# A change to a kernel

A Trainium2 kernel in raw Bass. Each change is traced through the code before it is run; then its result is given, and at the end why.

## The inputs

The reference program's inputs, by name, type and shape:

~~~text
x: float32 [4, 1024, 256]
ctx_1024: float32 [4, 77, 256]
fside_Bx16xSxS2_0: float32 [4, 16, 1024, 77]
L0_xattn_Wq: float32 [256, 256]
L0_xattn_bq: float32 [256]
L0_xattn_Wk: float32 [256, 256]
L0_xattn_bk: float32 [256]
L0_xattn_Wv: float32 [256, 256]
L0_xattn_bv: float32 [256]
L0_xattn_W1: float32 [256, 256]
L0_xattn_b1: float32 [256]
L0_xattn_W2: float32 [256, 256]
L0_xattn_b2: float32 [256]
L0_xattn_W3: float32 [256, 256]
L0_xattn_b3: float32 [256]
L0_xattn_gamma: float32 [1]
L1_xattn_wq: float32 [256, 1024]
L1_xattn_bq: float32 [1024]
L1_xattn_wk: float32 [256, 1024]
L1_xattn_bk: float32 [1024]
L1_xattn_wv: float32 [256, 1024]
L1_xattn_bv: float32 [1024]
L1_xattn_wo: float32 [1024, 256]
L1_xattn_bo: float32 [256]
L1_xattn_ln_g: float32 [256]
L1_xattn_ln_b: float32 [256]
~~~

## The kernel

This version passes the check below. Parts that the changes do not touch are left out, as marked.

~~~python
from contextlib import ExitStack
import concourse.bass as bass
from concourse import mybir
F32 = mybir.dt.float32
F32R = mybir.dt.float32r
ALU = mybir.AluOpType
ACT = mybir.ActivationFunctionType
AX = mybir.AxisListType
P = 128
NB, SEQ, D = 4, 1024, 256
KEYS, HEADS, DK = 77, 16, 64
DC = D // P
TILES = SEQ // P
GROUP = 4
GROUPS = TILES // GROUP
PAIRS = HEADS // 2
HK = HEADS * KEYS
HKP = -(-HK // P) * P
CH = HKP // P
PW = 2 * KEYS
AK = NB * KEYS
BANK = 512
SCORE_PAIRS = [(0, 3), (3, 6), (6, 8)]
SCORE_COLS = [(a * PW, b * PW) for a, b in SCORE_PAIRS]
PT_FILLS = [(0, 4), (4, 8), (8, 10)]
PT_BANK = [0, 1, 0]
HALVES = [(0, HEADS // 2), (HEADS // 2, HEADS)]
SLOTS = 4
YSLOTS = 4
VSTRIDE = P + PW
VWIDTH = P + PAIRS * VSTRIDE
SCALE = DK ** -0.5
EPS = 1e-6
VO_FILLS = CH // 2
VO_IN_STEP = [range(0, 3), range(3, VO_FILLS)]
assert SCALE == 0.125 and CH == PT_FILLS[-1][1]
C_BK0, C_BV0, C_BQ0, C_BQ1, C_BK1, C_BV1 = 0, 2, 4, 6, 14, 22
NCOLS = 30
R_BV0, R_B1, R_B2, R_B3, R_LNG, R_LNB = range(6)
def build(nc, x, xT, cT, fside, wq0, wk0T, wv0T, w1T, w2T, w3T, wqT, wk, wv, wo, cols, rows, bo, gamma, ident_in, out):
    x_v = x.rearrange("(b g i p) d -> p b g i d", b=NB, g=GROUPS, i=GROUP)
    xT_v = xT.rearrange("(c p) n -> p c n", p=P)
    f_v = fside.rearrange("(t p) n -> p t n", p=P)
    out_v = out.rearrange("(t p) n -> p t n", p=P)
    with ExitStack() as ctx:
        def sb(name, shape, dt=F32):
            return ctx.enter_context(nc.sbuf_tensor(name, shape, dt))
        def sem(name):
            return ctx.enter_context(nc.semaphore(name))
# ... lines 50 to 56 left out
        vvs_hi = sb("vvs_hi", [P, NB * BANK], F32R)
        vvs_lo = sb("vvs_lo", [P, NB * BANK], F32R)
        ln_gb = sb("ln_gb", [P, 2, D])
        ident = sb("ident", [P, P])
# ... lines 61 to 75 left out
        x1T_hi = sb("x1T_hi", [P, TILES, D], F32R)
        x1T_lo = sb("x1T_lo", [P, TILES, D], F32R)
        xrow = sb("xrow", [P, TILES * D])
        xT_sb = sb("xT_sb", [P, DC, SEQ])
        attn = sb("attn", [P, TILES * P])
        aT_hi = sb("aT_hi", [P, TILES, P], F32R)
        aT_lo = sb("aT_lo", [P, TILES, P], F32R)
        work = sb("work", [P, (YSLOTS + 4) * D])
        y = work[:, 0:YSLOTS * D].rearrange("p (s d) -> p s d", s=YSLOTS)
        th = work[:, YSLOTS * D:(YSLOTS + 2) * D].rearrange("p (s d) -> p s d", s=2)
        o_sb = work[:, (YSLOTS + 2) * D:(YSLOTS + 4) * D].rearrange("p (s d) -> p s d", s=2)
# ... lines 87 to 97 left out
        wv_sb = fs[:, DC * HEADS * DK:2 * DC * HEADS * DK].rearrange("p (c n) -> p c n", c=DC)
        w123 = xrow[:, 0:3 * DC * D].rearrange("p (w n) -> p w n", w=3)
        wsum = attn[:, 0:DC * D]
        wk0_sb = work[:, 0:DC * D].rearrange("p (c n) -> p c n", c=DC)
        wv0_sb = work[:, DC * D:2 * DC * D].rearrange("p (c n) -> p c n", c=DC)
        wq0_sb = work[:, 2 * DC * D:3 * DC * D].rearrange("p (c n) -> p c n", c=DC)
        vvs_raw = work[:, 3 * DC * D:3 * DC * D + BANK]
        kT0 = blk_v[:, 0:DC * AK].rearrange("p (c n) -> p c n", c=DC)
        vT0 = blk_v[:, DC * AK:2 * DC * AK].rearrange("p (c n) -> p c n", c=DC)
        cT_sb = rb1[:, 0:DC * AK].rearrange("p (c n) -> p c n", c=DC)
        bias_rows = blk_k[:, 0:4 * D].rearrange("p (r d) -> p r d", r=4)
        bq0_rep = rb1[:, DC * AK:DC * AK + DC * P].rearrange("p (c n) -> p c n", c=DC)
        ps = [ctx.enter_context(nc.psum_tensor(f"bank{i}", [P, BANK], F32)) for i in range(8)]
        S_BANK, T_BANK, O_BANK, E_BANK, X_BANK = ps[0:3], ps[3:5], ps[5], ps[6], ps[7]
        L0_BANK = [E_BANK, X_BANK]
        X1T_BANK = [O_BANK, T_BANK[1]]
        ld_ctx, ld_w0, ld_wkv, ld_w123, ld_vec, ld_w1 = (sem(f"ld_{n}") for n in ("ctx", "w0", "wkv", "w123", "vec", "w1"))
        f_loaded = [sem(f"f_loaded{i}") for i in range(SLOTS)]
        xT_loaded = sem("xT_loaded")
        x_loaded = [sem(f"x_loaded{g}") for g in range(GROUPS)]
        out_stored = [sem(f"out_stored{i}") for i in range(YSLOTS)]
        consts_set, wsum_ready, su_filled, su_act, su_dve = (sem(n) for n in ("consts_set", "wsum_ready", "su_filled", "su_act", "su_dve"))
        vvs_step, pads_set = sem("vvs_step"), sem("pads_set")
        vvs_chain, pool_chain = sem("vvs_chain"), sem("pool_chain")
        energy_filled, g_filled, rb_filled, attnT_filled = (sem(n) for n in ("energy_filled", "g_filled", "rb_filled", "attnT_filled"))
        l0_filled, x1T_filled, vo_filled = (sem(n) for n in ("l0_filled", "x1T_filled", "vo_filled"))
        scores_filled, pT_filled, out_filled = (sem(n) for n in ("scores_filled", "pT_filled", "out_filled"))
        blk_k_ready, g_hi_ready, exp0_done, aT_hi_ready = (sem(n) for n in ("blk_k_ready", "g_hi_ready", "exp0_done", "aT_hi_ready"))
        tanh_ready, x1T_hi_ready, vo_hi_ready, pT_hi_ready, exp_done = (sem(n) for n in ("tanh_ready", "x1T_hi_ready", "vo_hi_ready", "pT_hi_ready", "exp_done"))
        blk_v_ready, e_biased, negmax0_ready, rsum0_ready, g_lo_ready = (sem(n) for n in ("blk_v_ready", "e_biased", "negmax0_ready", "rsum0_ready", "g_lo_ready"))
        rb1_ready, aT_lo_ready, gated, x1T_lo_ready, vo_lo_ready = (sem(n) for n in ("rb1_ready", "aT_lo_ready", "gated", "x1T_lo_ready", "vo_lo_ready"))
        s_biased, negmax_ready, rsum_ready, pT_lo_ready = (sem(n) for n in ("s_biased", "negmax_ready", "rsum_ready", "pT_lo_ready"))
        y_summed, y_stats, y_meanvar, var_ready, y_normed = (sem(n) for n in ("y_summed", "y_stats", "y_meanvar", "var_ready", "y_normed"))
        attn_ready, x1_ready, f_biased, probs_ready = (sem(n) for n in ("attn_ready", "x1_ready", "f_biased", "probs_ready"))
        rstd_ready, y_scaled, y_final = (sem(n) for n in ("rstd_ready", "y_scaled", "y_final"))
        def f_slot(s, a=0, b=HK):
            return fs[:, (s % SLOTS) * HKP + a:(s % SLOTS) * HKP + b]
        SETUP = ([("kT0", i, "act") for i in range(DC)] + [("vT0", i, "dve") for i in range(DC)]
                 + [kv for j in range(PAIRS) for kv in (("kh", j, "act"), ("vh", j, "dve"))]
                 + [("m", i, "act") for i in range(DC)] + [("rb0", 0, "dve")] + [("vvs", b, "dve") for b in range(NB)])
        N_SETUP = len(SETUP)
        N_PADS_EARLY, N_PADS = 5, 9
        HEAD_WEIGHTS_USED = 2 * DC + 2 * PAIRS
        def evacuated(i):
            who = SETUP[i][2]
            return (su_act if who == "act" else su_dve), sum(w == who for _, _, w in SETUP[:i + 1])
        block = ctx.enter_context(nc.Block())
        @block.sync
        def _(sp):
            def load_xT(b):
                sp.dma_start(xT_sb[:, :, :], xT_v[:, :, bass.ds(b * SEQ, SEQ)]).then_inc(xT_loaded, 16)
            def load_x(b, g):
                sp.dma_start(xrow[:, g * GROUP * D:(g + 1) * GROUP * D].rearrange("p (i d) -> p i d", i=GROUP),
                             x_v[:, bass.ds(b, 1), g, :, :].rearrange("p b i d -> p (b i) d")).then_inc(x_loaded[g], 16)
            def load_f(b, s):
                sp.dma_start(f_slot(s), f_v[:, bass.ds(b * TILES + s, 1), :].rearrange("p t n -> p (t n)")).then_inc(f_loaded[s % SLOTS], 16)
            def store(b, s):
                sp.wait_ge(y_final, b * TILES + s + 1)
                sp.dma_start(out_v[:, bass.ds(b * TILES + s, 1), :].rearrange("p t n -> p (t n)"),
                             y[:, s % YSLOTS, :]).then_inc(out_stored[s % YSLOTS], 16)
            def batch(b, first, last):
                if not first:
                    store(b - 1, 5)
                    store(b - 1, 6)
                    sp.wait_ge(y_summed, b * TILES)
                    load_x(b, 1)
                    store(b - 1, 7)
                for s in range(TILES):
                    if s >= 2:
                        sp.wait_ge(pT_filled, 3 * (b * TILES + s - 1))
                        if s + 2 < TILES:
                            load_f(b, s + 2)
                        elif not last:
                            load_f(b + 1, s + 2 - TILES)
                    elif s + 2 < TILES:
                        if not first:
                            sp.wait_ge(pT_filled, 3 * (b * TILES + s - 1))
                        load_f(b, s + 2)
                    if s == 0 and not last:
                        sp.wait_ge(energy_filled, GROUPS * (b + 1))
                        load_xT(b + 1)
                    if s >= 3:
                        store(b, s - 3)
                    if s == 6 and not last:
                        sp.wait_ge(y_summed, b * TILES + 4)
                        load_x(b + 1, 0)
# ... lines 184 to 209 left out
        def _(pe):
            mm = nc.tensor.matmul
            def three_pass(dst, a_hi, a_lo, b_hi, b_lo, start, stop):
                mm(dst, a_hi, b_hi, start=start, stop=False)
                mm(dst, a_hi, b_lo, start=False, stop=False)
                return mm(dst, a_lo, b_hi, start=False, stop=stop)
            def setup():
                pe.wait_ge(ld_ctx, 16)
                pe.wait_ge(ld_w0, 48)
                for i, (what, n, _) in enumerate(SETUP):
# ... lines 220 to 231 left out
                    for c in range(DC):
# ... lines 233 to 237 left out
                        elif what == "kh":
                            ins = mm(dst[:, 0:AK], wk_sb[:, c, n * P:(n + 1) * P], cT_sb[:, c, :], start=first, stop=last)
                        elif what == "vh":
                            ins = mm(dst[:, 0:AK], wv_sb[:, c, n * P:(n + 1) * P], cT_sb[:, c, :], start=first, stop=last)
                        elif what == "m":
                            ins = mm(dst[:, 0:AK], wq0_sb[:, c, n * P:(n + 1) * P], kT0[:, c, :], start=first, stop=last)
                        elif what == "rb0":
                            ins = mm(dst[:, 0:AK], bq0_rep[:, c, :], kT0[:, c, :], start=first, stop=last)
                        elif what == "vvs":
                            ins = mm(dst[0:KEYS, 0:D], cT_sb[:, c, n * KEYS:(n + 1) * KEYS], wv0_sb[:, c, :], start=first, stop=last)
                    if what == "vvs":
                        for c in range(DC):
                            ins = mm(dst[0:KEYS, D:2 * D], vT0[:, c, n * KEYS:(n + 1) * KEYS], wsum[:, c * D:(c + 1) * D],
                                     start=c == 0, stop=c == DC - 1)
                    ins.then_inc(su_filled, 1)
            def energy(b, g, prev):
                if prev:
                    pe.wait_ge(gated, b * TILES - 1 + g)
                for i in range(GROUP):
                    for c in range(DC):
                        ins = mm(L0_BANK[g][:, i * P:(i + 1) * P], xT_sb[:, c, (g * GROUP + i) * P:(g * GROUP + i + 1) * P],
                                 m_all[:, c, bass.ds(b * KEYS, P)], start=c == 0, stop=c == DC - 1)
                ins.then_inc(energy_filled, 1)
            def g_fill(b, n, prev):
                c, k = n // 3, n % 3
                if c == 0 and prev:
                    pe.wait_ge(s_biased, 3 * b * TILES - 2 + k)
                elif c:
                    pe.wait_ge(g_lo_ready, b * 6 + n - 2)
                a, e = SCORE_PAIRS[k]
                for pr in range(a, e):
                    ins = mm(S_BANK[k][:, (pr - a) * PW:(pr - a + 1) * PW], wqT_sb[:, pr, c * P:(c + 1) * P],
                             blk_k[:, pr * PW:(pr + 1) * PW], start=True, stop=True)
                ins.then_inc(g_filled, 1)
            def rb_fill(b, k):
                pe.wait_ge(g_lo_ready, b * 6 + 4 + k)
                a, e = SCORE_PAIRS[k]
                for pr in range(a, e):
                    ins = mm(S_BANK[k][:, (pr - a) * PW:(pr - a + 1) * PW], bq_rep[:, pr, :],
                             blk_k[:, pr * PW:(pr + 1) * PW], start=True, stop=True)
                ins.then_inc(rb_filled, 1)
            def attnT(b, g):
                pe.wait_ge(e_biased, b * GROUPS + g + 1)
                pe.wait_ge(attn_ready, b * GROUPS + g + 1)
                for i in range(GROUP):
                    ins = nc.tensor.transpose(L0_BANK[g][:, i * P:(i + 1) * P], attn[:, (g * GROUP + i) * P:(g * GROUP + i + 1) * P], ident[:, :])
                ins.then_inc(attnT_filled, 1)
            def l0_out(b, i):
                if i < 2:
                    pe.wait_ge(aT_lo_ready, b * GROUPS + i + 1)
                else:
                    pe.wait_ge(gated, b * TILES + i - 1)
                v = bass.ds(b * BANK, BANK)
                three_pass(L0_BANK[i % 2][:, :], aT_hi[:, i, :], aT_lo[:, i, :], vvs_hi[:, v], vvs_lo[:, v], True, True).then_inc(l0_filled, 1)
            def x1T(b, i, prev):
                pe.wait_ge(x1_ready, b * TILES + i + 1)
                if i >= 2:
                    pe.wait_ge(x1T_lo_ready, b * TILES + i - 1)
                elif prev and i == 0:
                    pe.wait_ge(y_summed, b * TILES)
                elif prev:
                    pe.wait_ge(pT_lo_ready, 3 * b * TILES - 1)
                for c in range(DC):
                    ins = nc.tensor.transpose(X1T_BANK[i % 2][:, c * P:(c + 1) * P], xrow[:, i * D + c * P:i * D + (c + 1) * P], ident[:, :])
                ins.then_inc(x1T_filled, 1)
            def vo_fill(b, n, prev):
                if n == 0:
                    pe.wait_ge(blk_v_ready, b + 1)
                    if prev:
                        pe.wait_ge(pT_lo_ready, 3 * b * TILES)
                elif n == 1:
                    pe.wait_ge(x1T_lo_ready, (b + 1) * TILES)
                else:
                    pe.wait_ge(vo_lo_ready, b * VO_FILLS + n - 1)
                for half in range(2):
                    c = 2 * n + half
                    dst = T_BANK[n % 2][:, half * D:(half + 1) * D]
                    pairs = [pr for pr in range(PAIRS) if pr * PW < (c + 1) * P and (pr + 1) * PW > c * P]
                    for pr in pairs:
                        at = P + pr * VSTRIDE + c * P - pr * PW
                        ins = mm(dst, blk_v[:, at:at + P], wo_sb[:, pr, :], start=pr == pairs[0], stop=c > 0 and pr == pairs[-1])
                    if c == 0:
                        ins = mm(dst, sel_h0[:, :], bo_sb[:, :], start=False, stop=True)
                ins.then_inc(vo_filled, 1)
            def scores(b, s, k, first_tile_of_batch):
                if k == 0:
                    pe.wait_ge(x1T_lo_ready, b * TILES + s + 1)
                if first_tile_of_batch:
                    pe.wait_ge(rb1_ready, 3 * b + k + 1)
                    if k == 0:
                        pe.wait_ge(g_lo_ready, (b + 1) * 6)
                else:
                    pe.wait_ge(s_biased, 3 * (b * TILES + s) - 2 + k)
                a, e = SCORE_COLS[k]
                for c in range(DC):
                    ins = three_pass(S_BANK[k][:, 0:e - a], x1T_hi[:, s, c * P:(c + 1) * P], x1T_lo[:, s, c * P:(c + 1) * P],
                                     g_hi[:, c, a:e], g_lo[:, c, a:e], c == 0, c == DC - 1)
                ins.then_inc(scores_filled, 1)
            def pT(b, s, k):
                at = 3 * (b * TILES + s)
                if k < 2:
                    pe.wait_ge(probs_ready, 2 * (b * TILES + s) + k + 1)
                if k == 2:
                    pe.wait_ge(pT_lo_ready, at + 1)
                elif s == 0 and k == 0:
                    pe.wait_ge(vo_lo_ready, (b + 1) * VO_FILLS)
                elif s > 0:
                    pe.wait_ge(pT_lo_ready, at - (0 if k == 0 else 1))
                c0, c1 = PT_FILLS[k]
                for c in range(c0, c1):
# ... lines 348 to 350 left out
            def pv(b, s, k):
                pe.wait_ge(pT_lo_ready, 3 * (b * TILES + s) + k + 1)
                if k == 0 and s == 0:
                    pe.wait_ge(x1T_lo_ready, (b + 1) * TILES)
                elif k == 0:
                    pe.wait_ge(y_summed, b * TILES + s)
                c0, c1 = PT_FILLS[k]
                for c in range(c0, c1):
                    ins = three_pass(O_BANK[:, 0:D], pt_hi[:, c, :], pt_lo[:, c, :], vo_hi[:, c, :], vo_lo[:, c, :], c == 0, c == CH - 1)
                if k == 2:
                    ins.then_inc(out_filled, 1)
            def head(b, prev, cur):
                if cur:
                    pe.wait_ge(xT_loaded, 16 * (b + 1))
                    energy(b, 0, prev)
                    energy(b, 1, prev)
                if prev:
                    pT(b - 1, 6, 0)
                    pT(b - 1, 6, 1)
                if cur:
                    pe.wait_ge(blk_k_ready, b + 1)
                    for n in range(3):
                        g_fill(b, n, prev)
                if prev:
                    pT(b - 1, 6, 2)
                if cur:
                    for n in range(3, 6):
                        g_fill(b, n, prev)
                if prev:
                    for k in range(3):
                        pv(b - 1, 6, k)
                if cur:
                    attnT(b, 0)
                if prev:
                    pT(b - 1, 7, 0)
                    pT(b - 1, 7, 1)
                if cur:
                    rb_fill(b, 0)
                    rb_fill(b, 1)
                if prev:
                    pT(b - 1, 7, 2)
                if cur:
                    rb_fill(b, 2)
                    attnT(b, 1)
                if prev:
                    for k in range(3):
                        pv(b - 1, 7, k)
                if cur:
                    for i in range(TILES):
                        l0_out(b, i)
                        if i:
                            x1T(b, i - 1, prev)
                    x1T(b, TILES - 1, prev)
            def batch(b, prev):
                head(b, prev, True)
                for s in range(TILES):
                    if s < 2:
                        for k in range(3):
                            scores(b, s, k, s == 0)
                        for n in VO_IN_STEP[s]:
                            vo_fill(b, n, prev)
                        continue
                    pT(b, s - 2, 0)
                    scores(b, s, 0, False)
                    pT(b, s - 2, 1)
                    scores(b, s, 1, False)
                    pT(b, s - 2, 2)
                    pv(b, s - 2, 0)
                    scores(b, s, 2, False)
                    pv(b, s - 2, 1)
                    pv(b, s - 2, 2)
# ... lines 422 to 433 left out
        def _(act):
            copy = nc.scalar.copy
            act.dma_start(ident[:, :], ident_in).then_inc(ld_vec, 16)
            act.dma_start(cols_sb[:, :], cols).then_inc(ld_vec, 16)
            act.dma_start(small[:, 0:1], gamma.partition_broadcast(P)).then_inc(ld_vec, 16)
            act.dma_start(bias_rows, rows[R_BV0:R_B3 + 1, :].partition_broadcast(P)).then_inc(ld_vec, 16)
            act.dma_start(ln_gb[:, :, :], rows[R_LNG:R_LNB + 1, :].partition_broadcast(P)).then_inc(ld_vec, 16)
            act.dma_start(bo_sb[:, :], bo).then_inc(ld_vec, 16)
            def setup():
                act.wait_ge(ld_vec, 96)
                for c in range(DC):
                    ins = copy(bq0_rep[:, c, :], cols_sb[:, C_BQ0 + c:C_BQ0 + c + 1].broadcast_to([P, P]))
                ins.then_inc(consts_set, 1)
                for pr in range(PAIRS):
                    copy(bq_rep[:, pr, :], cols_sb[:, C_BQ1 + pr:C_BQ1 + pr + 1].broadcast_to([P, P]))
                act.wait_ge(pads_set, N_PADS_EARLY)
                for i, (what, n, who) in enumerate(SETUP):
                    src = ps[i % 8][:, 0:AK]
                    if what == "vvs":
                        act.wait_ge(vvs_step, 3 * n + 1)
                        copy(vvs_hi[0:KEYS, n * BANK:(n + 1) * BANK], vvs_raw[0:KEYS, :]).then_inc(vvs_step, 1)
                        continue
                    if who != "act":
                        continue
                    act.wait_ge(su_filled, i + 1)
                    if what == "kT0":
                        ins = nc.scalar.activation(kT0[:, n, :], src, ACT.Identity, bias=cols_sb[:, C_BK0 + n:C_BK0 + n + 1])
                    elif what == "kh":
                        if n == 0:
                            act.wait_ge(wsum_ready, 1)
                        ins = nc.scalar.activation(kh_all[:, n, :], src, ACT.Identity, bias=bk8[:, n:n + 1], scale=SCALE)
                    else:
                        ins = copy(m_all[:, n, 0:AK], src)
                    ins.then_inc(su_act, 1)
            def blk_k_copy(b, prev):
                if prev:
                    act.wait_ge(rb_filled, 3 * b)
                view = blk_k[:, :].rearrange("p (r n) -> p r n", r=PAIRS)
                copy(view[0:DK, :, 0:KEYS], kh_all[0:DK, :, bass.ds(b * KEYS, KEYS)])
                copy(view[DK:P, :, KEYS:PW], kh_all[DK:P, :, bass.ds(b * KEYS, KEYS)]).then_inc(blk_k_ready, 1)
            def g_split(b, n):
                c, k = n // 3, n % 3
                a, e = SCORE_COLS[k]
                act.wait_ge(g_filled, b * 6 + n + 1)
                copy(g_hi[:, c, a:e], S_BANK[k][:, 0:e - a]).then_inc(g_hi_ready, 1)
            def vo_split(b, n):
                act.wait_ge(vo_filled, b * VO_FILLS + n + 1)
                copy(vo_hi[:, 2 * n:2 * n + 2, :].rearrange("p c n -> p (c n)"), T_BANK[n % 2][:, :]).then_inc(vo_hi_ready, 1)
            def exp0(b, g):
                act.wait_ge(negmax0_ready, b * GROUPS + g + 1)
                for i in range(g * GROUP, (g + 1) * GROUP):
                    e = attn[:, i * P:i * P + KEYS]
                    ins = nc.scalar.activation(e, e, ACT.Exp, bias=negmax0[:, i:i + 1], accum_out=sums0[:, i:i + 1])
                ins.then_inc(exp0_done, 1)
            def aT_split(b, g):
                act.wait_ge(attnT_filled, b * GROUPS + g + 1)
                copy(aT_hi[:, g * GROUP:(g + 1) * GROUP, :].rearrange("p i n -> p (i n)"), L0_BANK[g][:, :]).then_inc(aT_hi_ready, 1)
            def tanh(b, i):
                act.wait_ge(l0_filled, b * TILES + i + 1)
                nc.scalar.activation(th[:, i % 2, :], L0_BANK[i % 2][:, D:2 * D], ACT.Tanh, scale=0.5).then_inc(tanh_ready, 1)
            def x1T_split(b, i):
                act.wait_ge(x1T_filled, b * TILES + i + 1)
                copy(x1T_hi[:, i, :], X1T_BANK[i % 2][:, 0:D]).then_inc(x1T_hi_ready, 1)
            def pT_split(b, s, k):
                c0, c1 = PT_FILLS[k]
                act.wait_ge(pT_filled, 3 * (b * TILES + s) + k + 1)
                copy(pt_hi[:, c0:c1, :].rearrange("p c n -> p (c n)"), T_BANK[PT_BANK[k]][:, 0:(c1 - c0) * P]).then_inc(pT_hi_ready, 1)
            def exp(b, s, h0, h1):
                if h0 == 0:
                    act.wait_ge(negmax_ready, b * TILES + s + 1)
                for h in range(h0, h1):
                    e = f_slot(s, h * KEYS, (h + 1) * KEYS)
                    ins = nc.scalar.activation(e, e, ACT.Exp, bias=negmax[:, s % 2, h:h + 1], accum_out=sums[:, s % 2, h:h + 1])
                    if h + 1 in (HALVES[0][1], HALVES[1][1]):
                        ins.then_inc(exp_done, 1)
            def head(b, prev, cur):
                if cur:
                    blk_k_copy(b, prev)
                if prev:
                    pT_split(b - 1, 6, 0)
                    pT_split(b - 1, 6, 1)
                    exp(b - 1, 7, 0, 2)
                if cur:
                    for n in range(3):
                        g_split(b, n)
                if prev:
                    pT_split(b - 1, 6, 2)
                if cur:
                    exp0(b, 0)
                    for n in range(3, 6):
                        g_split(b, n)
                if prev:
                    exp(b - 1, 7, 2, 16)
                if cur:
                    exp0(b, 1)
                    aT_split(b, 0)
                if prev:
                    for k in range(3):
                        pT_split(b - 1, 7, k)
                if cur:
                    aT_split(b, 1)
                    for i in range(TILES):
                        tanh(b, i)
                        if i:
                            x1T_split(b, i - 1)
                    x1T_split(b, TILES - 1)
            def batch(b, prev):
                head(b, prev, True)
                for s in range(TILES):
                    if s == 0:
                        for n in VO_IN_STEP[0]:
                            vo_split(b, n)
                        continue
                    if s == 1:
                        exp(b, 0, 0, HALVES[0][1])
                        for n in VO_IN_STEP[1]:
                            vo_split(b, n)
                        exp(b, 0, HALVES[1][0], HEADS)
                        continue
                    pT_split(b, s - 2, 0)
                    exp(b, s - 1, 0, 2)
                    pT_split(b, s - 2, 1)
                    exp(b, s - 1, 2, 5)
                    pT_split(b, s - 2, 2)
                    exp(b, s - 1, 5, HEADS)
            setup()
            act.wait_ge(su_dve, 2 * DC // 2 + PAIRS)
            act.wait_ge(pads_set, N_PADS)
            batch(0, False)
            with act.Fori(1, NB) as b:
# ... lines 564 to 566 left out
        def _(dve):
            v = nc.vector
            def setup():
# ... lines 570 to 581 left out
                for i, (what, n, who) in enumerate(SETUP):
# ... lines 583 to 592 left out
                    else:
# ... lines 594 to 600 left out
                        v.tensor_tensor(vvs_lo[0:KEYS, n * BANK:(n + 1) * BANK], vvs_raw[0:KEYS, :],
                                        vvs_hi[0:KEYS, n * BANK:(n + 1) * BANK], ALU.subtract).then_inc(vvs_step, 1)
                        continue
                    ins.then_inc(su_dve, 1)
            def blk_v_copy(b, prev):
                if prev:
                    dve.wait_ge(vo_filled, b * VO_FILLS)
                view = blk_v[:, P:].rearrange("p (r n) -> p r n", r=PAIRS)
                v.tensor_copy(view[0:DK, :, 0:KEYS], vh_all[0:DK, :, bass.ds(b * KEYS, KEYS)])
                v.tensor_copy(view[DK:P, :, KEYS:PW], vh_all[DK:P, :, bass.ds(b * KEYS, KEYS)]).then_inc(blk_v_ready, 1)
            def energy(b, g):
                e = attn[:, g * GROUP * P:(g + 1) * GROUP * P].rearrange("p (i n) -> p i n", i=GROUP)[:, :, 0:KEYS]
                dve.wait_ge(energy_filled, b * GROUPS + g + 1)
                v.tensor_tensor(e, L0_BANK[g][:, :].rearrange("p (i n) -> p i n", i=GROUP)[:, :, 0:KEYS],
                                rb0[:, bass.ds(b * KEYS, KEYS)].unsqueeze(1).broadcast_to([P, GROUP, KEYS]), ALU.add).then_inc(e_biased, 1)
                dve.wait_ge(e_biased, b * GROUPS + g + 1)
                v.tensor_reduce(negmax0[:, g * GROUP:(g + 1) * GROUP], e, AX.X, ALU.max, negate=True).then_inc(negmax0_ready, 1)
            def rsum0_of(b, g):
                dve.wait_ge(exp0_done, b * GROUPS + g + 1)
                v.reciprocal(rsum0[:, g * GROUP:(g + 1) * GROUP], sums0[:, g * GROUP:(g + 1) * GROUP]).then_inc(rsum0_ready, 1)
            def g_split(b, n):
                c, k = n // 3, n % 3
                a, e = SCORE_COLS[k]
                dve.wait_ge(g_hi_ready, b * 6 + n + 1)
                v.tensor_tensor(g_lo[:, c, a:e], S_BANK[k][:, 0:e - a], g_hi[:, c, a:e], ALU.subtract).then_inc(g_lo_ready, 1)
            def rb_copy(b, k, prev):
                a, e = SCORE_COLS[k]
                if k == 0 and prev:
                    dve.wait_ge(f_biased, b * TILES)
                dve.wait_ge(rb_filled, 3 * b + k + 1)
                v.tensor_scalar(rb1[:, a:e], S_BANK[k][:, 0:e - a], 0.5, None, ALU.mult).then_inc(rb1_ready, 1)
            def aT_split(b, g):
                dve.wait_ge(aT_hi_ready, b * GROUPS + g + 1)
                sl = slice(g * GROUP, (g + 1) * GROUP)
                v.tensor_tensor(aT_lo[:, sl, :].rearrange("p i n -> p (i n)"), L0_BANK[g][:, :],
                                aT_hi[:, sl, :].rearrange("p i n -> p (i n)"), ALU.subtract).then_inc(aT_lo_ready, 1)
            def gate(b, i, prev):
                dve.wait_ge(tanh_ready, b * TILES + i + 1)
                if i >= 2 or prev:
                    dve.wait_ge(x1_ready, b * TILES + i - 1)
                v.scalar_tensor_tensor(out=o_sb[:, i % 2, :], in0=th[:, i % 2, :], scalar=1.0, in1=L0_BANK[i % 2][:, 0:D],
                                       op0=ALU.add, op1=ALU.mult).then_inc(gated, 1)
            def x1T_split(b, i):
                dve.wait_ge(x1T_hi_ready, b * TILES + i + 1)
                v.tensor_tensor(x1T_lo[:, i, :], X1T_BANK[i % 2][:, 0:D], x1T_hi[:, i, :], ALU.subtract).then_inc(x1T_lo_ready, 1)
            def vo_split(b, n):
                dve.wait_ge(vo_hi_ready, b * VO_FILLS + n + 1)
                v.tensor_tensor(vo_lo[:, 2 * n:2 * n + 2, :].rearrange("p c n -> p (c n)"), T_BANK[n % 2][:, :],
                                vo_hi[:, 2 * n:2 * n + 2, :].rearrange("p c n -> p (c n)"), ALU.subtract).then_inc(vo_lo_ready, 1)
            def s_bias(b, s, k):
                a, e = SCORE_COLS[k]
                if k == 0:
                    dve.wait_ge(f_biased, b * TILES + s + 1)
                dve.wait_ge(scores_filled, 3 * (b * TILES + s) + k + 1)
                v.scalar_tensor_tensor(out=f_slot(s, a, e), in0=f_slot(s, a, e), scalar=2.0, in1=S_BANK[k][:, 0:e - a],
                                       op0=ALU.mult, op1=ALU.add).then_inc(s_biased, 1)
            def s_max(b, s):
                dve.wait_ge(s_biased, 3 * (b * TILES + s + 1))
                v.tensor_reduce(negmax[:, s % 2, :], f_slot(s).rearrange("p (h n) -> p h n", h=HEADS), AX.X, ALU.max,
                                negate=True).then_inc(negmax_ready, 1)
            def recip(b, s, half):
                h0, h1 = HALVES[half]
                dve.wait_ge(exp_done, 2 * (b * TILES + s) + half + 1)
                v.reciprocal(rsum[:, s % 2, h0:h1], sums[:, s % 2, h0:h1]).then_inc(rsum_ready, 1)
            def pT_split(b, s, k):
                c0, c1 = PT_FILLS[k]
                dve.wait_ge(pT_hi_ready, 3 * (b * TILES + s) + k + 1)
                v.tensor_tensor(pt_lo[:, c0:c1, :].rearrange("p c n -> p (c n)"), T_BANK[PT_BANK[k]][:, 0:(c1 - c0) * P],
                                pt_hi[:, c0:c1, :].rearrange("p c n -> p (c n)"), ALU.subtract).then_inc(pT_lo_ready, 1)
            def ln_stats(b, s, may_be_first):
                t = b * TILES + s
                if not (may_be_first and s < YSLOTS):
                    dve.wait_ge(out_stored[s % YSLOTS], 16 * (TILES // YSLOTS) * b + 16 * (s // YSLOTS))
                dve.wait_ge(out_filled, t + 1)
                yt = y[:, s % YSLOTS, :]
                v.tensor_tensor(yt, O_BANK[:, 0:D], xrow[:, s * D:(s + 1) * D], ALU.add).then_inc(y_summed, 1)
                dve.wait_ge(y_summed, t + 1)
                v.bn_stats(stats[:, :], yt).then_inc(y_stats, 1)
                dve.wait_ge(ld_vec, 96)
                dve.wait_ge(y_stats, t + 1)
                v.bn_aggr(meanvar[:, s % YSLOTS, :], stats[:, :]).then_inc(y_meanvar, 1)
                dve.wait_ge(y_meanvar, t + 1)
                v.tensor_scalar(var_eps[:, s % YSLOTS:s % YSLOTS + 1], meanvar[:, s % YSLOTS, 1:2], EPS, None, ALU.add).then_inc(var_ready, 1)
            def ln_norm(b, s):
                yt = y[:, s % YSLOTS, :]
                dve.wait_ge(rstd_ready, b * TILES + s + 1)
                v.tensor_scalar(yt, yt, meanvar[:, s % YSLOTS, 0:1], rstd[:, s % YSLOTS:s % YSLOTS + 1],
                                ALU.subtract, ALU.mult).then_inc(y_normed, 1)
            def head(b, prev, cur):
                if cur:
                    blk_v_copy(b, prev)
                    energy(b, 0)
                    energy(b, 1)
                if prev:
                    pT_split(b - 1, 6, 0)
                    pT_split(b - 1, 6, 1)
                    ln_norm(b - 1, 5)
                if cur:
                    for n in range(3):
                        g_split(b, n)
                if prev:
                    pT_split(b - 1, 6, 2)
                if cur:
                    rsum0_of(b, 0)
                    for n in range(3, 6):
                        g_split(b, n)
                if prev:
                    recip(b - 1, 7, 0)
                    ln_stats(b - 1, 6, False)
                    recip(b - 1, 7, 1)
                if cur:
                    rsum0_of(b, 1)
                    aT_split(b, 0)
                if prev:
                    ln_norm(b - 1, 6)
                    pT_split(b - 1, 7, 0)
                    pT_split(b - 1, 7, 1)
                if cur:
                    rb_copy(b, 0, prev)
                    rb_copy(b, 1, prev)
                if prev:
                    pT_split(b - 1, 7, 2)
                if cur:
                    rb_copy(b, 2, prev)
                    aT_split(b, 1)
                if prev:
                    ln_stats(b - 1, 7, False)
                if cur:
                    for i in range(TILES):
                        gate(b, i, prev)
                        if i:
                            x1T_split(b, i - 1)
                        if i == 1 and prev:
                            ln_norm(b - 1, 7)
                    x1T_split(b, TILES - 1)
                elif prev:
                    ln_norm(b - 1, 7)
            def batch(b, prev):
                head(b, prev, True)
                for s in range(TILES):
                    if s < 2:
                        for k in range(3):
                            s_bias(b, s, k)
                        s_max(b, s)
                        if s:
                            recip(b, 0, 0)
                        for n in VO_IN_STEP[s]:
                            vo_split(b, n)
                        if s:
                            recip(b, 0, 1)
                        continue
                    pT_split(b, s - 2, 0)
                    s_bias(b, s, 0)
                    pT_split(b, s - 2, 1)
                    if s > 2:
                        ln_norm(b, s - 3)
                    s_bias(b, s, 1)
                    pT_split(b, s - 2, 2)
                    recip(b, s - 1, 0)
                    s_bias(b, s, 2)
                    s_max(b, s)
                    recip(b, s - 1, 1)
                    ln_stats(b, s - 2, not prev)
# ... lines 764 to 772 left out
        def _(pool):
            g_ = nc.gpsimd
            def f_bias(b, s):
                pool.wait_ge(f_loaded[s % SLOTS], 16 * ((TILES // SLOTS) * b + s // SLOTS + 1))
                if s == 0:
                    pool.wait_ge(rb1_ready, 3 * (b + 1))
                g_.tensor_tensor(f_slot(s), f_slot(s), rb1[:, :], ALU.add).then_inc(f_biased, 1)
            def normalise(b, s, half):
                h0, h1 = HALVES[half]
                pool.wait_ge(rsum_ready, 2 * (b * TILES + s) + half + 1)
                p = f_slot(s, h0 * KEYS, h1 * KEYS).rearrange("p (h n) -> p h n", n=KEYS)
                g_.tensor_tensor(p, p, rsum[:, s % 2, h0:h1].unsqueeze(2).broadcast_to([P, h1 - h0, KEYS]), ALU.mult).then_inc(probs_ready, 1)
            def normalise0(b, g):
                pool.wait_ge(rsum0_ready, b * GROUPS + g + 1)
                e = attn[:, g * GROUP * P:(g + 1) * GROUP * P].rearrange("p (i n) -> p i n", i=GROUP)[:, :, 0:KEYS]
                g_.tensor_tensor(e, e, rsum0[:, g * GROUP:(g + 1) * GROUP].unsqueeze(2).broadcast_to([P, GROUP, KEYS]),
                                 ALU.mult).then_inc(attn_ready, 1)
            def x1(b, i):
                if i % GROUP == 0:
                    pool.wait_ge(x_loaded[i // GROUP], 16 * (b + 1))
                pool.wait_ge(gated, b * TILES + i + 1)
                xt = xrow[:, i * D:(i + 1) * D]
                g_.tensor_tensor(xt, xt, o_sb[:, i % 2, :], ALU.add).then_inc(x1_ready, 1)
            def rstd_of(b, s):
                pool.wait_ge(var_ready, b * TILES + s + 1)
                j = s % YSLOTS
                g_.tensor_tensor(rstd[:, j:j + 1], var_eps[:, j:j + 1], small[:, 1:2], ALU.pow).then_inc(rstd_ready, 1)
            def ln_affine(b, s):
                yt = y[:, s % YSLOTS, :]
                pool.wait_ge(y_normed, b * TILES + s + 1)
                g_.tensor_tensor(yt, yt, ln_gb[:, 0, :], ALU.mult).then_inc(y_scaled, 1)
                pool.wait_ge(y_scaled, b * TILES + s + 1)
                g_.tensor_tensor(yt, yt, ln_gb[:, 1, :], ALU.add).then_inc(y_final, 1)
            def head(b, prev, cur):
                if prev:
                    rstd_of(b - 1, 5)
                    ln_affine(b - 1, 5)
                if cur:
                    normalise0(b, 0)
                if prev:
                    normalise(b - 1, 7, 0)
                    rstd_of(b - 1, 6)
                    normalise(b - 1, 7, 1)
                if cur:
                    normalise0(b, 1)
                if prev:
                    ln_affine(b - 1, 6)
                    rstd_of(b - 1, 7)
                if cur:
                    for i in range(TILES):
                        x1(b, i)
                        if i == 1 and prev:
                            ln_affine(b - 1, 7)
                        if i == 3:
                            f_bias(b, 0)
                else:
                    ln_affine(b - 1, 7)
            def batch(b, prev):
                head(b, prev, True)
                for s in range(TILES):
                    if s > 2:
                        rstd_of(b, s - 3)
                    if s + 1 < TILES:
                        f_bias(b, s + 1)
                    if s > 2:
                        ln_affine(b, s - 3)
                    if s:
                        normalise(b, s - 1, 0)
                        normalise(b, s - 1, 1)
# ... lines 842 to 844 left out
            g_.memset(sel_h0[:, 0:KEYS], 1.0).then_inc(pads_set, 1)
            g_.memset(vvs_hi[:, :].bitcast(F32), 0.0).then_inc(pads_set, 1)
            g_.memset(vvs_lo[:, :].bitcast(F32), 0.0).then_inc(pads_set, 1)
            g_.memset(m_all[:, :, AK:], 0.0).then_inc(pads_set, 1)
            pool.wait_ge(su_filled, HEAD_WEIGHTS_USED)
# ... lines 850 to 859 left out
_OUT = (NB, SEQ, D)
def kernel(**inputs):
# ... lines 862 to 881 left out
    args = [nc.dram_tensor(k, v.shape, mybir.dt.from_np(v.dtype), kind="ExternalInput").ap() for k, v in arrays.items()]
    args.append(nc.dram_tensor("out_0", (NB * SEQ, D), F32, kind="ExternalOutput").ap())
# ... lines 884 to 887 left out
~~~

## The check

Each version is built for the chip and then run in the instruction-level simulator with its race detector on. The run must end, and the outputs must be finite and agree with the reference within bounds. A version can fail by a data race, a semaphore race, a deadlock, NaN or inf, wrong values, a read of memory that it has not written, or a refusal by the build. The simulator fills memory that was never written with NaN and refuses most reads of bytes that still belong to an earlier tile.

## Change 1, to the kernel above

~~~diff
--- before.py
+++ after.py
@@ -32,6 +32,7 @@
 SCALE = DK ** -0.5
 EPS = 1e-6
 VO_FILLS = CH // 2
+X1T_LAG = 2
 VO_IN_STEP = [range(0, 3), range(3, VO_FILLS)]
 assert SCALE == 0.125 and CH == PT_FILLS[-1][1]
 C_BK0, C_BV0, C_BQ0, C_BQ1, C_BK1, C_BV1 = 0, 2, 4, 6, 14, 22
@@ -110,7 +111,9 @@
         ps = [ctx.enter_context(nc.psum_tensor(f"bank{i}", [P, BANK], F32)) for i in range(8)]
         S_BANK, T_BANK, O_BANK, E_BANK, X_BANK = ps[0:3], ps[3:5], ps[5], ps[6], ps[7]
         L0_BANK = [E_BANK, X_BANK]
-        X1T_BANK = [O_BANK, T_BANK[1]]
+        GATE_BANK = [E_BANK, X_BANK, S_BANK[1], S_BANK[2]]
+        X1T_BANK = [O_BANK, T_BANK[1], S_BANK[0]]
+        NG, NX = len(GATE_BANK), len(X1T_BANK)
         ld_ctx, ld_w0, ld_wkv, ld_w123, ld_vec, ld_w1 = (sem(f"ld_{n}") for n in ("ctx", "w0", "wkv", "w123", "vec", "w1"))
         f_loaded = [sem(f"f_loaded{i}") for i in range(SLOTS)]
         xT_loaded = sem("xT_loaded")
@@ -252,7 +255,7 @@
                     ins.then_inc(su_filled, 1)
             def energy(b, g, prev):
                 if prev:
-                    pe.wait_ge(gated, b * TILES - 1 + g)
+                    pe.wait_ge(gated, b * TILES - NG + 1 + g)
                 for i in range(GROUP):
                     for c in range(DC):
                         ins = mm(L0_BANK[g][:, i * P:(i + 1) * P], xT_sb[:, c, (g * GROUP + i) * P:(g * GROUP + i + 1) * P],
@@ -283,22 +286,28 @@
                     ins = nc.tensor.transpose(L0_BANK[g][:, i * P:(i + 1) * P], attn[:, (g * GROUP + i) * P:(g * GROUP + i + 1) * P], ident[:, :])
                 ins.then_inc(attnT_filled, 1)
             def l0_out(b, i):
-                if i < 2:
-                    pe.wait_ge(aT_lo_ready, b * GROUPS + i + 1)
-                else:
-                    pe.wait_ge(gated, b * TILES + i - 1)
+                if i % GROUP == 0:
+                    pe.wait_ge(aT_lo_ready, b * GROUPS + i // GROUP + 1)
+                if i == 1:
+                    pe.wait_ge(aT_lo_ready, b * GROUPS + 2)
+                elif i in (2, 3):
+                    pe.wait_ge(rb1_ready, 3 * b + i)
+                elif i >= NG:
+                    pe.wait_ge(gated, b * TILES + i - NG + 1)
                 v = bass.ds(b * BANK, BANK)
-                three_pass(L0_BANK[i % 2][:, :], aT_hi[:, i, :], aT_lo[:, i, :], vvs_hi[:, v], vvs_lo[:, v], True, True).then_inc(l0_filled, 1)
+                three_pass(GATE_BANK[i % NG][:, :], aT_hi[:, i, :], aT_lo[:, i, :], vvs_hi[:, v], vvs_lo[:, v], True, True).then_inc(l0_filled, 1)
             def x1T(b, i, prev):
                 pe.wait_ge(x1_ready, b * TILES + i + 1)
-                if i >= 2:
-                    pe.wait_ge(x1T_lo_ready, b * TILES + i - 1)
+                if i >= NX:
+                    pe.wait_ge(x1T_lo_ready, b * TILES + i - NX + 1)
+                elif i == 2:
+                    pe.wait_ge(rb1_ready, 3 * b + 1)
                 elif prev and i == 0:
                     pe.wait_ge(y_summed, b * TILES)
                 elif prev:
                     pe.wait_ge(pT_lo_ready, 3 * b * TILES - 1)
                 for c in range(DC):
-                    ins = nc.tensor.transpose(X1T_BANK[i % 2][:, c * P:(c + 1) * P], xrow[:, i * D + c * P:i * D + (c + 1) * P], ident[:, :])
+                    ins = nc.tensor.transpose(X1T_BANK[i % NX][:, c * P:(c + 1) * P], xrow[:, i * D + c * P:i * D + (c + 1) * P], ident[:, :])
                 ins.then_inc(x1T_filled, 1)
             def vo_fill(b, n, prev):
                 if n == 0:
@@ -323,9 +332,11 @@
                 if k == 0:
                     pe.wait_ge(x1T_lo_ready, b * TILES + s + 1)
                 if first_tile_of_batch:
-                    pe.wait_ge(rb1_ready, 3 * b + k + 1)
                     if k == 0:
                         pe.wait_ge(g_lo_ready, (b + 1) * 6)
+                        pe.wait_ge(x1T_lo_ready, (b + 1) * TILES)
+                    else:
+                        pe.wait_ge(gated, (b + 1) * TILES)
                 else:
                     pe.wait_ge(s_biased, 3 * (b * TILES + s) - 2 + k)
                 a, e = SCORE_COLS[k]
@@ -396,11 +407,11 @@
                     for k in range(3):
                         pv(b - 1, 7, k)
                 if cur:
-                    for i in range(TILES):
-                        l0_out(b, i)
-                        if i:
-                            x1T(b, i - 1, prev)
-                    x1T(b, TILES - 1, prev)
+                    for i in range(TILES + X1T_LAG):
+                        if i < TILES:
+                            l0_out(b, i)
+                        if i >= X1T_LAG:
+                            x1T(b, i - X1T_LAG, prev)
             def batch(b, prev):
                 head(b, prev, True)
                 for s in range(TILES):
@@ -490,10 +501,10 @@
                 copy(aT_hi[:, g * GROUP:(g + 1) * GROUP, :].rearrange("p i n -> p (i n)"), L0_BANK[g][:, :]).then_inc(aT_hi_ready, 1)
             def tanh(b, i):
                 act.wait_ge(l0_filled, b * TILES + i + 1)
-                nc.scalar.activation(th[:, i % 2, :], L0_BANK[i % 2][:, D:2 * D], ACT.Tanh, scale=0.5).then_inc(tanh_ready, 1)
+                nc.scalar.activation(th[:, i % 2, :], GATE_BANK[i % NG][:, D:2 * D], ACT.Tanh, scale=0.5).then_inc(tanh_ready, 1)
             def x1T_split(b, i):
                 act.wait_ge(x1T_filled, b * TILES + i + 1)
-                copy(x1T_hi[:, i, :], X1T_BANK[i % 2][:, 0:D]).then_inc(x1T_hi_ready, 1)
+                copy(x1T_hi[:, i, :], X1T_BANK[i % NX][:, 0:D]).then_inc(x1T_hi_ready, 1)
             def pT_split(b, s, k):
                 c0, c1 = PT_FILLS[k]
                 act.wait_ge(pT_filled, 3 * (b * TILES + s) + k + 1)
@@ -510,33 +521,34 @@
                 if cur:
                     blk_k_copy(b, prev)
                 if prev:
+                    exp(b - 1, 7, 0, 7)
                     pT_split(b - 1, 6, 0)
                     pT_split(b - 1, 6, 1)
-                    exp(b - 1, 7, 0, 2)
                 if cur:
                     for n in range(3):
                         g_split(b, n)
                 if prev:
                     pT_split(b - 1, 6, 2)
-                if cur:
-                    exp0(b, 0)
+                    exp(b - 1, 7, 7, 10)
+                if cur:
                     for n in range(3, 6):
                         g_split(b, n)
-                if prev:
-                    exp(b - 1, 7, 2, 16)
-                if cur:
+                    exp0(b, 0)
+                if prev:
+                    exp(b - 1, 7, 10, 16)
+                if cur:
+                    aT_split(b, 0)
                     exp0(b, 1)
-                    aT_split(b, 0)
                 if prev:
                     for k in range(3):
                         pT_split(b - 1, 7, k)
                 if cur:
                     aT_split(b, 1)
-                    for i in range(TILES):
-                        tanh(b, i)
-                        if i:
-                            x1T_split(b, i - 1)
-                    x1T_split(b, TILES - 1)
+                    for i in range(TILES + X1T_LAG):
+                        if i < TILES:
+                            tanh(b, i)
+                        if i >= X1T_LAG:
+                            x1T_split(b, i - X1T_LAG)
             def batch(b, prev):
                 head(b, prev, True)
                 for s in range(TILES):
@@ -638,11 +650,11 @@
                 dve.wait_ge(tanh_ready, b * TILES + i + 1)
                 if i >= 2 or prev:
                     dve.wait_ge(x1_ready, b * TILES + i - 1)
-                v.scalar_tensor_tensor(out=o_sb[:, i % 2, :], in0=th[:, i % 2, :], scalar=1.0, in1=L0_BANK[i % 2][:, 0:D],
+                v.scalar_tensor_tensor(out=o_sb[:, i % 2, :], in0=th[:, i % 2, :], scalar=1.0, in1=GATE_BANK[i % NG][:, 0:D],
                                        op0=ALU.add, op1=ALU.mult).then_inc(gated, 1)
             def x1T_split(b, i):
                 dve.wait_ge(x1T_hi_ready, b * TILES + i + 1)
-                v.tensor_tensor(x1T_lo[:, i, :], X1T_BANK[i % 2][:, 0:D], x1T_hi[:, i, :], ALU.subtract).then_inc(x1T_lo_ready, 1)
+                v.tensor_tensor(x1T_lo[:, i, :], X1T_BANK[i % NX][:, 0:D], x1T_hi[:, i, :], ALU.subtract).then_inc(x1T_lo_ready, 1)
             def vo_split(b, n):
                 dve.wait_ge(vo_hi_ready, b * VO_FILLS + n + 1)
                 v.tensor_tensor(vo_lo[:, 2 * n:2 * n + 2, :].rearrange("p c n -> p (c n)"), T_BANK[n % 2][:, :],
@@ -700,17 +712,17 @@
                         g_split(b, n)
                 if prev:
                     pT_split(b - 1, 6, 2)
-                if cur:
-                    rsum0_of(b, 0)
+                    recip(b - 1, 7, 0)
+                if cur:
                     for n in range(3, 6):
                         g_split(b, n)
-                if prev:
-                    recip(b - 1, 7, 0)
+                    rsum0_of(b, 0)
+                if prev:
                     ln_stats(b - 1, 6, False)
                     recip(b - 1, 7, 1)
                 if cur:
+                    aT_split(b, 0)
                     rsum0_of(b, 1)
-                    aT_split(b, 0)
                 if prev:
                     ln_norm(b - 1, 6)
                     pT_split(b - 1, 7, 0)
@@ -726,13 +738,13 @@
                 if prev:
                     ln_stats(b - 1, 7, False)
                 if cur:
-                    for i in range(TILES):
-                        gate(b, i, prev)
-                        if i:
-                            x1T_split(b, i - 1)
+                    for i in range(TILES + X1T_LAG):
+                        if i < TILES:
+                            gate(b, i, prev)
+                        if i >= X1T_LAG:
+                            x1T_split(b, i - X1T_LAG)
                         if i == 1 and prev:
                             ln_norm(b - 1, 7)
-                    x1T_split(b, TILES - 1)
                 elif prev:
                     ln_norm(b - 1, 7)
             def batch(b, prev):
@@ -807,10 +819,10 @@
                 if prev:
                     rstd_of(b - 1, 5)
                     ln_affine(b - 1, 5)
+                    normalise(b - 1, 7, 0)
                 if cur:
                     normalise0(b, 0)
                 if prev:
-                    normalise(b - 1, 7, 0)
                     rstd_of(b - 1, 6)
                     normalise(b - 1, 7, 1)
                 if cur:
~~~

### Trace

1. Hunks in the diff's order.
   - Constant `X1T_LAG = 2`.
   - `GATE_BANK` = ps6, ps7, ps1, ps2 and `X1T_BANK` = ps5, ps4, ps0, so `NG` = 4 and `NX` = 3.
   - PE `energy`: new `gated` target.
   - PE `l0_out`: four-bank ring and new waits.
   - PE `x1T`: three-bank ring, with a `rb1_ready` wait at i = 2.
   - PE `scores`: first-tile waits on `x1T_lo_ready` and `gated` replace `rb1_ready`.
   - PE `head`: the loop lags x1T by two.
   - ACT `tanh`, `x1T_split`: the new banks. `th` stays indexed `i % 2`.
   - ACT `head`: exp, exp0 and aT_split reordered, with the lagged loop.
   - DVE `gate`, `x1T_split`: the new banks; `head` reordered and lagged.
   - Pool `head`: `normalise(b - 1, 7, 0)` moves ahead of `normalise0(b, 0)`.

2. `energy` with b = 1: `gated >= b * TILES - NG + 1 + g` gives 5 for g = 0 and 6 for g = 1. The last users of ps6 and ps7 in batch 0 are l0 tiles 4 and 5 (4 % 4 = 0, 5 % 4 = 1), whose gates are increments 5 and 6. Each gate waits for its own tanh, so both readers are covered.

3. `l0_out` banks, b = 0.
   - i = 0 writes ps6 after `aT_lo_ready` 1, and i = 1 writes ps7 after 2; these are the last readers of the attnT fills.
   - i = 2 writes ps1 after `rb1_ready` 2, and i = 3 writes ps2 after 3. Those increments come from `rb_copy` k = 1 and k = 2, the readers of those banks.
   - i = 4 takes the first `if` (`aT_lo_ready` 2) and then the separate chain's `gated` 1, so tile 0 has left ps6. i = 7 waits for `gated` 4, so tile 3 has left ps2.
   - The banks hold up.

4. `x1T` banks, b = 0. i = 2 writes ps0 after `rb1_ready` 1. i = 3 returns to ps5 with `x1T_lo_ready` 1, and i = 7 returns to ps4 with `x1T_lo_ready` 5, which is tile 4. For b > 0, i = 0 still waits for `y_summed` and i = 1 for `pT_lo_ready` 24b - 1, the second fill of tile 7 in ps4. These match.

5. Does `scores` lose protection with `rb1_ready` gone? For k = 0, `x1T_lo_ready` 8(b+1) says tiles 2 and 5 have left ps0, and x1T(2) itself waited for `rb1_ready`. For k = 1 and 2, `gated` 8(b+1) covers tiles 2, 3, 6 and 7. l0_out(2) and l0_out(3) carried the rb waits earlier on the same PE stream. `vo_fill` n = 1 and `pv` at s = 0 still ask for all eight `x1T_lo_ready` increments, which covers ps4 and ps5.

6. Which other buffers did the old `gated` wait protect? Formerly `l0_out(i)`, i >= 2, waited for `gated, b * TILES + i - 1`, the gate of tile i - 2. `tanh(i)` waits only for `l0_filled, b * TILES + i + 1`, so that chain also ordered `tanh(i)`'s write of `th[:, i % 2, :]` after `gate(i - 2)`'s read of the same half. The ring now asks only for tile i - 4, while `th` still has two slots. Another path must supply the order.

7. First possible trip, b = 0, i = 2, slot th[:, 0, :].
   - ACT issues tanh(0), tanh(1), tanh(2), and only then x1T_split(0), since `if i >= X1T_LAG` follows the tanh of the same iteration.
   - tanh(2) needs `l0_filled` 3. PE l0_out(2) needs `rb1_ready` 2, after l0_out(1) with `aT_lo_ready` 2. No x1T precedes l0_out(2) on PE.
   - On DVE, rb_copy(0), rb_copy(1), rb_copy(2) and aT_split(0, 1) all come before gate(0). All these increments can exist before gate(0) has run.
   - gate(0) reads `in0=th[:, i % 2, :]` after `tanh_ready` 1. Nothing makes tanh(2) wait for `gated` 1.
   - ACT's FIFO only issues tanh(2) behind tanh(0). `gate(2)` waits for `x1_ready` 1, but that protects `o_sb`, not `th`.
   - tanh(2)'s write and gate(0)'s read of the same SBUF bytes are therefore unordered.

8. Does the order appear later? Middle trip, i = 5, slot 1. Before tanh(5), ACT has done x1T_split(2), whose `x1T_filled` 3 follows PE x1T(2), which waited for `x1_ready` 3, behind Pool x1(2) and gate(2). l0_out(5) adds `gated` 2. The needed gate is gate(3), `gated` 4, which neither path reaches. Last trip, i = 7: x1T_split(4) gives gate(4), while gate(5) is needed. The gap is one tile at every steady trip, and wider at i = 2 and 3. In batches b > 0, `ln_norm(b - 1, 7)` between gate(1) and gate(2) on DVE delays the reader further.

9. Does the reordered head deadlock first (b >= 1)?
   - ACT's leading exp(7, 0..7) needs negmax of tile 7, made by `s_max` in the previous batch.
   - DVE recip(7, 0) needs exp through head 8, done by ACT's exp(7, 7, 10) after pT_split(6, 2), whose fill PE issues after g_fill 0 to 2. No cycle forms.
   - Pool's normalise(7, 0) follows that recip and then frees normalise0(0). attnT(0) is fed before DVE's aT_split(0), and exp0(1) and rsum0_of(1) follow on both engines.
   - In the lagged loop, l0_out(4) needs gate(0), which needs only tanh(0). x1T(0) needs x1(0). These progress.

10. `o_sb` is still protected: gate(i) waits for `x1_ready, b * TILES + i - 1`, which is tile i - 2. New operands are PSUM banks read by ACT and DVE and written by PE, with one PSUM input in each DVE instruction; no illegal operand appears. The setup and kernel lines left out do not bear on the `th` path, whose loops are printed.

11. Weighing: the PSUM rings, score waits and reordered head hold. The two-slot `th` lost its write-after-read order when the gate ring grew to four and the lag to two. The unordered pair tanh(2) and gate(0) arises already in batch 0 and on every schedule as a missing edge. Stale or overwritten tanh values would be a consequence of timing. The race detector should be expected to report a data race on `th` first.

Verdict before the run: it fails with a data race (chance of passing: 4 in 100).

### Result

The version failed with a data race.

~~~text
RaceCondition: Single-core race (core 0)
WRITE(work) without proper synchronization with prior op READ(work) which is DVE instruction #50, but this WRITE is only synchronized with DVE instructions through #49.
Prior Instruction I-2913 : DVE TensorScalarPtr wait:S[tanh_ready]>=1 out=[dt.float32@work_set+1536:[[2048, 128], [1, 256]]] in=[dt.float32@work_set+1024:[[2048, 128], [1, 256]], 1, dt.float32@bank6_set:[[512, 128], [1, 256]]] op0=AluOpType.add reverse0=False op1=AluOpType.mult reverse1=False apply_transpose=False is_tensor_scalar_addr=False is_scalar_tensor_tensor=True is_tensor_tensor_scan=False negate_second_output=False  update:S[gated]++1
Current Instruction I-2193 : ACT Activation wait:S[l0_filled]>=3 out=[dt.float32@work_set+1024:[[2048, 128], [1, 256]]] in=[dt.float32@bank1_set+256:[[512, 128], [1, 256]], 0, 0.5, 0] func=ActivationFunctionType.Tanh  update:S[tanh_ready]++1
~~~

## Trying a fix

Step 7 found this: work+1024 is th slot 0 (YSLOTS*D), bank6 is gate(0)'s input, bank1 with l0_filled>=3 is tanh(2)'s. ACT's write reaches only DVE #49; gate(0) is #50. A repair must give tanh its own wait on the gate two tiles back.

~~~diff
--- before.py
+++ after.py
@@ -502,4 +502,6 @@
             def tanh(b, i):
                 act.wait_ge(l0_filled, b * TILES + i + 1)
+                if i >= 2:
+                    act.wait_ge(gated, b * TILES + i - 1)
                 nc.scalar.activation(th[:, i % 2, :], GATE_BANK[i % NG][:, D:2 * D], ACT.Tanh, scale=0.5).then_inc(tanh_ready, 1)
             def x1T_split(b, i):
~~~

tanh(i) now follows gate(i - 2), the last reader of its th half. Tiles 0 and 1 of a later batch inherit gated 8b through PE's earlier score waits and l0_filled. The PSUM rings and the lag stay. No cycle is expected: gate(i - 2) needs only older tanh, x1 and x1T_split work, all issued before tanh(i) on ACT. The remaining risk is a second fault in the reordered head, where the buffers recounted hold. Chance of passing: 90 in 100.

The patched version passed the check.

The run confirms that the added wait removes the reported race and that no other fault shows; the patched version was not run on a chip. It cures the fault and gives up only `tanh` running ahead of the gate two tiles back.

The forecast's "needs only older tanh, x1 and x1T_split work" is false: for b >= 1, gate(2) is also behind `ln_norm(b - 1, 7)` on DVE. Also, `x1` is issued on Pool. The try's "must" is too strict: four `th` slots, with a larger `work`, would also give the order, since `l0_out(i)` for i >= 4 waits for the gate four tiles back. That was not run.

## Why change 1 failed

Before the change, `l0_out(i)` for i >= 2 waited for the gate two tiles back, so `l0_filled` also guarded the reused half of `th`. The rule comes from the code and the message. The Trainium skill's architecture overview says engines run in parallel and synchronize only through semaphores, so on a chip a later tanh may overwrite a half before its gate reads it. The failing version was not run on a chip.

The trace in hindsight. The verdict was right. Step 6 found the lost order and step 7 the exact pair.

Step 8 is false in "wider at i = 2 and 3". Before tanh(3), ACT has issued x1T_split(0), which follows x1(0) and gate(0), while gate(1) is needed: one tile. At i = 2 only gate(0) is missing: also one.

Step 9's "exp through head 8" is off: the increment comes at h + 1 = 8, so h = 7. Its "which needs only tanh(0)" omits a wait: for b >= 1 gate(0) also waits for `x1_ready` 8b - 1, which the previous batch's x1(6) has already supplied, so no deadlock follows.

The patched version keeps the rings, score waits and reordered head of steps 2 to 5 and 9, so those doubts close for the simulator. Step 10's "do not bear on the `th` path" is not shown: `wq0_sb` lies on the same bytes of `work` as `th`, and its load is among the lines left out. The verdict does not rest on them.

To carry over. When a ring of buffers is deepened and its reuse wait relaxed, check every other buffer on the same path that keeps its old slot count, and find what still orders its rewrite after the last read.
